# A change to a kernel

A Trainium2 kernel in raw Bass. Each change is traced through the code before it is run; then its result is given, and at the end why.

## The inputs

From the reference program:

~~~python
kernel_name = 'mk_gps_d2_gnn_r8_1a3e74'
~~~

The reference program's inputs, by name, type and shape:

~~~text
x: float32 [6250, 256]
src: int32 [200000]
dst: int32 [200000]
edge_weight: float32 [200000]
L0_gnn_Wq: float32 [256, 25]
L0_gnn_bq: float32 [25]
L0_gnn_Wk: float32 [256, 25]
L0_gnn_bk: float32 [25]
L0_mix_Wqkv: float32 [768, 256]
L0_mix_ln1_g: float32 [256]
L0_mix_ln1_b: float32 [256]
L0_mix_W1: float32 [256, 256]
L0_mix_b1: float32 [256]
L0_mix_W2: float32 [256, 256]
L0_mix_b2: float32 [256]
L0_mix_ln2_g: float32 [256]
L0_mix_ln2_b: float32 [256]
L0_ffn_attention_mask: float32 [8, 1, 1, 512]
L0_ffn_wr: float32 [256, 1]
L0_ffn_br: float32 [1]
L0_ffn_w1: float32 [256, 1024]
L0_ffn_b1: float32 [1024]
L0_ffn_w2: float32 [1024, 256]
L0_ffn_b2: float32 [256]
L1_gnn_W: float32 [256, 256]
L1_gnn_b: float32 [256]
L1_mix_Wq: float32 [256, 256]
L1_mix_Wk: float32 [256, 256]
L1_mix_Wv: float32 [256, 256]
L1_mix_Wm: float32 [256, 256]
L1_mix_W1: float32 [512, 512]
L1_mix_W2: float32 [512, 256]
L1_mix_g1: float32 [256]
L1_mix_b1: float32 [256]
L1_mix_g2: float32 [256]
L1_mix_b2: float32 [256]
L1_ffn_Wr: float32 [256, 8]
L1_ffn_br: float32 [8]
L1_ffn_W1: float32 [8, 256, 512]
L1_ffn_b1: float32 [8, 512]
L1_ffn_W2: float32 [8, 512, 256]
L1_ffn_b2: float32 [8, 256]
L1_ffn_gamma: float32 [256]
L1_ffn_beta: float32 [256]
~~~

## The kernel

This version passes the check below. Parts that the changes do not touch are left out, as marked.

~~~python
import concourse.bass as bass
from concourse import mybir
from contextlib import ExitStack
import numpy as np
F32 = mybir.dt.float32
I32 = mybir.dt.int32
BF16 = mybir.dt.bfloat16
U16 = mybir.dt.uint16
ALU = mybir.AluOpType
ACT = mybir.ActivationFunctionType
AX = mybir.AxisListType
P = 128
N, D, E = 6250, 256, 200000
KF = D // P
B = 125
NB = N // B
CH = 2
NC = NB // CH
TOK = CH * B
# ... lines 20 to 23 left out
EC = EP // P
# ... lines 25 to 32 left out
LN_EPS, ATT_EPS = 1e-5, 1e-6
TOPK = N // 2 - 1
SLOT = 17
# ... lines 36 to 38 left out
R, R_DVE = 5, 3
class Steps:
    def __init__(self, eng, sem):
        self.eng, self.sem, self.base, self.n = eng, sem, 0, 0
# ... lines 43 to 46 left out
    def mark(self, ins):
        ins.then_inc(self.sem, 1)
        self.n += 1
    def all(self):
        self.eng.wait_ge(self.sem, self.base + self.n)
# ... lines 52 to 55 left out
    def __init__(self, eng, times, steps=None, per=0):
        self.eng, self.times, self.steps, self.per = eng, times, steps, per
# ... lines 58 to 71 left out
def gps_kernel(nc, A, out):
    ctx = ExitStack()
    phase_sems = []
    def sem(name):
        held = nc.semaphore(name)
        phase_sems.append((held, held.__enter__()))
        return phase_sems[-1][1]
    def pool_dma_sem(name):
        return ctx.enter_context(nc.semaphore(name))
    def end_phase():
        with nc.Block() as block:
            @block.sync
            def _(sp):
                for _, s in phase_sems:
                    sp.sem_clear(s)
        while phase_sems:
            phase_sems.pop()[0].__exit__(None, None, None)
    def sb(c, name, shape, dt=F32):
        return c.enter_context(nc.sbuf_tensor(name, shape, dt))
    def pb(c, name, shape=(P, 512), dt=F32):
        return c.enter_context(nc.psum_tensor(name, list(shape), dt))
    def one(ap):
        return ap.rearrange("p a n -> p (a n)")
    def rows(dram):
        return dram.rearrange("(b p) d -> p b d", p=B)
    table0 = nc.dram_tensor("table0", [N, D + SMALL], F32).ap()
    table1 = nc.dram_tensor("table1", [N, D], F32).ap()
# ... lines 99 to 101 left out
    with ctx:
        ident = sb(ctx, "ident", [P, P])
        ones = sb(ctx, "ones", [P, P])
# ... lines 105 to 118 left out
        X = sb(ctx, "X", [B, NB, D])
        room = sb(ctx, "room", [P, NB, D])
        U = room[0:B, :, :]
# ... lines 122 to 134 left out
        cls, base, pace = piece(NB + 1), piece(NB + 1), piece(2)
        class Places:
            def __init__(self, dve, steps, blk, base, pos, posi, first, n):
                self.dve, self.st, self.cols, self.n = dve, steps, slice(first, first + n), n
                self.blk, self.base, self.pos, self.posi = blk, base, pos, posi
# ... lines 140 to 208 left out
                loaded = [sem(f"head_loaded_{n}") for n in ("dst", "src", "wgt")]
# ... lines 210 to 364 left out
                    def _(sp):
                        with sp.If(sp.value_load(fallen[0:1, 0:1], min_val=0, max_val=EP) > 0):
                            sp.wait_ge(pos_done, 1)
                            sp.dma_start(spill_pos[0], blki[:, :]).then_inc(stored, 16)
                            sp.wait_ge(stored, 16)
                            mv.sp(sp)
                    @block.gpsimd
                    def _(pool):
                        with pool.If(pool.value_load(fallen[0:1, 0:1], min_val=0, max_val=EP) > 0):
                            mv.pool(pool)
        class Mover:
            def __init__(self, name, which, at, turns, sent, before):
                self.which, self.at, self.turns = which, at, turns
                self.sent, self.before = sent, before
                if turns:
                    self.filled = [sem(f"{name}_filled{h}") for h in range(2)]
                    self.settled = sem(name + "_settled")
# ... lines 382 to 405 left out
        def mover(name, turns):
            mv = Mover(name, 1, moved[0], turns, sent, 8 * moved[0])
            moved[0] += 2 * SLOT * turns
            return mv
        def layer_norm(name, src, dst, affine=None, into=None, plus=None, turns=0):
            with ExitStack() as c:
                stats = sb(c, name + "_stats", [B, NB, 6])
                mean = sb(c, name + "_mean", [B, NB])
                half = sb(c, name + "_half", [B, NB])
                var = sb(c, name + "_var", [B, NB])
                rstd = sb(c, name + "_rstd", [B, NB])
                gain = sb(c, name + "_gain", [B, D])
                offset = sb(c, name + "_offset", [B, D])
                shift = sb(c, name + "_shift", [B, NB])
                own, var_done, sd_done, loaded, plus_done, shift_done, scaled = (
                    sem(name + x) for x in ("_own", "_var", "_sd", "_loaded", "_plus", "_shift", "_scaled"))
                mv = mover(name, turns)
                with nc.Block() as block:
                    @block.sync
                    def _(sp):
                        if affine:
                            sp.dma_start(gain[:, :], affine[0].partition_broadcast(B)).then_inc(loaded, 16)
                            sp.dma_start(offset[:, :], affine[1].partition_broadcast(B)).then_inc(loaded, 16)
                        mv.sp(sp)
# ... lines 430 to 445 left out
                    def _(act):
                        act.wait_ge(var_done, 1)
                        act.activation(rstd[:, :], var[:, :], ACT.Sqrt, bias=eps[0:B, 0:1]).then_inc(sd_done, 1)
                        if not affine:
                            act.wait_ge(shift_done, 1)
                            with loop(act, NB // R) as t:
                                for i in range(R_DVE, R):
                                    r = bass.ds(t * R + i, 1)
                                    act.activation(one(dst[0:B, r, :]), one(src[0:B, r, :]), ACT.Identity, bias=shift[:, r], scale=rstd[:, r])
                    @block.vector
                    def _(dve):
# ... lines 457 to 468 left out
                        dve.scalar_tensor_tensor(var[:, :], var[:, :], 1.0 / D, half[:, :], ALU.mult, ALU.add).then_inc(var_done, 1)
                        dve.wait_ge(sd_done, 1)
                        st(dve.reciprocal(rstd[:, :], rstd[:, :]))
                        if affine:
                            dve.wait_ge(loaded, 32)
                            with loop(dve, NB // R, st, R) as t:
# ... lines 475 to 479 left out
                                for i in range(R):
                                    r = bass.ds(t * R + i, 1)
                                    s = one(src[0:B, r, :])
                                    dve.scalar_tensor_tensor(s, s, rstd[:, r], offset[:, :], ALU.mult, ALU.add).then_inc(scaled, 1)
                        else:
                            dve.scalar_tensor_tensor(shift[:, :], mean[:, :], -1.0, rstd[:, :], ALU.mult, ALU.mult).then_inc(shift_done, 1)
                            with loop(dve, NB // R) as t:
                                for i in range(R_DVE):
# ... lines 488 to 493 stand in the diff
            xT = sb(c, name + "_xT", [P, n_src * KF, TOK])
            psT = [pb(c, f"{name}_psT{i}") for i in range(n_src)]
            staged, turned, xT_done = (sem(name + x) for x in ("_staged", "_turned", "_xT"))
            def stage_rows(act, k):
                for i, src in enumerate(srcs):
                    act.wait_ge(turned, k)
                    act.activation(stage[:, i, :, :], src[0:B, bass.ds(k * CH, CH), :], ACT.Copy).then_inc(staged, 1)
# ... lines 501 to 519 left out
            def act_chunks(act, rest):
                def chunk(k, end):
                    act.wait_ge(turned, k + 1)
                    for i in range(n_src):
                        act.activation(xT[:, i * KF:(i + 1) * KF, :].rearrange("p f t -> p (f t)"),
                                       psT[i][:, 0:KF * TOK], ACT.Copy).then_inc(xT_done, 1)
# ... lines 526 to 528 left out
                stage_rows(act, 0)
                with loop(act, NC - 1) as k:
# ... lines 531 to 537 stand in the diff
                w1 = [sb(c, f"{name}_w1_{e}", [P, nk, width]) for e in range(len(experts))]
                w2 = [sb(c, f"{name}_w2_{e}", [P, nf, D]) for e in range(len(experts))]
                b1 = [sb(c, f"{name}_b1_{e}", [P, nf]) for e in range(len(experts))]
                b2 = [sb(c, f"{name}_b2_{e}", [B, D]) for e in range(len(experts))]
                hT = sb(c, name + "_hT", [P, len(experts) * nf, TOK])
                tmp = sb(c, name + "_tmp", [B, CH, D])
                psH = [pb(c, f"{name}_psH{i}") for i in range(2)]
                psY = [pb(c, f"{name}_psY{e}") for e in range(len(experts))]
# ... lines 546 to 551 stand in the diff
                    def _(sp):
                        for e, w in enumerate(experts):
                            for dst, src in ((w1[e][:, :, :], w[0]), (b1[e][:, :], w[1]), (w2[e][:, :, :], w[2]), (b2[e][:, :], w[3])):
# ... lines 555 to 562 stand in the diff
                    @block.tensor
                    def _(pe):
                        pe.wait_ge(loaded, n_loads)
# ... lines 566 to 574 left out
                        def second(k):
                            pe.wait_ge(fin, k)
# ... lines 577 to 586 left out
                    def _(act):
                        act.wait_ge(loaded, n_loads)
# ... lines 589 to 595 left out
                    @block.vector
                    def _(dve):
# ... lines 598 to 612 stand in the diff
                with nc.Block() as block:
# ... lines 614 to 629 stand in the diff
                                for f in range(KF):
                                    last = pe.matmul(psY[0:B, b * D:(b + 1) * D], xT[:, f, b * B:(b + 1) * B], w[:, f, :],
# ... lines 632 to 635 left out
                    def _(act):
                        act_chunks(act, lambda k: None)
# ... lines 638 to 648 stand in the diff
                wkv = sb(c, name + "_wkv", [P, KF, 2 * D])
# ... lines 650 to 655 left out
                if edge:
# ... lines 657 to 660 left out
                    q_all = flat[:, 0:NB * SMALL].rearrange("p (b n) -> p b n", n=SMALL)
# ... lines 662 to 667 stand in the diff
                pos_own, pos_done = sem(name + "_pos_own"), sem(name + "_positions")
                qk_mm, qk_done, low_done = sem(name + "_qk_mm"), sem(name + "_qk"), sem(name + "_low")
                with nc.Block() as block:
                    @block.sync
                    def _(sp):
                        sp.dma_start(wkv[:, :, :], wkv_dram).then_inc(loaded, 16)
                        if edge:
# ... lines 675 to 691 stand in the diff
                    @block.tensor
                    def _(pe):
                        pe.wait_ge(loaded, n_loads)
                        pe.wait_ge(setup, 1)
                        def first(k):
# ... lines 697 to 701 left out
                            if edge:
                                for b in range(CH):
                                    o = psQ[0:B, b * 64:b * 64 + 2 * SMALL]
                                    pe.matmul(o, ones[0:1, 0:B], bqk[:, :], start=True, stop=False)
                                    for f in range(KF):
                                        pe.matmul(o, xT[:, f, b * B:(b + 1) * B], wqk[:, f, :], start=False, stop=(f == KF - 1))
                                for f in range(KF):
# ... lines 709 to 720 stand in the diff
                                                     v_sb[:, b, f, :], start=(b == 0), stop=(b == CH - 1))
# ... lines 722 to 724 left out
                    def _(act):
                        act.wait_ge(loaded, n_loads)
                        act.wait_ge(setup, 1)
                        def rest(k):
                            act.wait_ge(low_done, k + 1)
                            for b in range(CH):
                                act.activation(v_sb[:, b, :, 0:P], psKV[b][0:B, D:2 * D].rearrange("p (f d) -> p f d", f=KF),
                                               ACT.Copy).then_inc(v_done, 1)
                            act.activation(e_sb[:, :, :], e_sb[:, :, :], ACT.Exp).then_inc(e_done, 1)
                            if edge:
                                act.wait_ge(qk_mm, k + 1)
                                q = psQ[0:B, 0:64 * CH].rearrange("p (b n) -> p b n", b=CH)
                                act.activation(q_all[:, bass.ds(k * CH, CH), :], q[:, :, 0:SMALL], ACT.Tanh).then_inc(qk_done, 1)
# ... lines 738 to 744 stand in the diff
                        dve.memset(kvd[:, :, :], 0.0)
                        st(dve.memset(kva[:, :], 0.0))
                        dve.memset(v_sb[:, :, :, P:P + 1], 1.0).then_inc(setup, 1)
# ... lines 748 to 764 left out
                        dve.wait_ge(a_done, NC)
# ... lines 766 to 770 left out
                        if edge:
                            dve.wait_ge(qk_done, 3 * NC)
                            st(dve.tensor_tensor(k_all[:, :, :], k_all[:, :, :], q_all[:, :, :], ALU.mult))
# ... lines 774 to 786 stand in the diff
                    sem(name + x) for x in ("_loaded", "_q_mm", "_low", "_e", "_q", "_m_mm", "_fin", "_own"))
                mv = mover(name, turns)
                with nc.Block() as block:
# ... lines 790 to 802 stand in the diff
                                    last = pe.matmul(psQ[f][:, 0:TOK], wq[:, j, f * P:(f + 1) * P], xT[:, j, :],
                                                     start=(j == 0), stop=(j == KF - 1))
                            last.then_inc(q_mm, 1)
                        def second(k):
                            pe.wait_ge(q_done, k + 1)
                            pe.wait_ge(fin, k)
# ... lines 809 to 815 left out
                    def _(act):
                        def rest(k):
                            act.wait_ge(low_done, k + 1)
                            act.activation(e_sb[:, :, :], e_sb[:, :, :], ACT.Exp).then_inc(e_done, 1)
                        act_chunks(act, rest)
# ... lines 821 to 827 stand in the diff
                            last.then_inc(low_done, 1)
# ... lines 829 to 839 left out
                            for b in range(CH):
                                u = one(U[:, bass.ds(k * CH + b, 1), :])
# ... lines 842 to 851 stand in the diff
                "p (r s w) -> p r s w", r=RING, s=SUB)
            rows_t = XN[:, :, :].rearrange("p b d -> p (b d)")[:, 0:RING * SUB * width].rearrange(
                "p (r s w) -> p r s w", r=RING, s=SUB)
            rec_v = rec_d[which].rearrange("(g p s) w -> g p (s w)", p=P, s=SUB)
            group_ready = [sem(f"{name}_group{s}") for s in range(RING)]
            rec_ready = [sem(f"{name}_rec{s}") for s in range(RING)]
            got = [pool_dma_sem(f"{name}_got{s}") for s in range(RING)]
            arrived, used, settled = (sem(f"{name}_{x}") for x in ("arrived", "used", "settled"))
# ... lines 860 to 918 left out
        def edge_softmax(edge):
# ... lines 920 to 922 left out
            with ExitStack() as c:
# ... lines 924 to 951 left out
                    def _(dve):
                        dve.tensor_copy(U[:, :, :], XN[0:B, :, :])
                with nc.Block() as block:
                    @block.sync
                    def _(sp):
                        sp_part(sp)
                    @block.gpsimd
                    def _(pool):
                        pool_part(pool)
# ... lines 961 to 1051 left out
                    def _(dve):
# ... lines 1053 to 1078 left out
                        def add(t, s):
                            d = s % 2
                            b = dve.value_load(step_blk[0][0:1, bass.ds(step(t, s), 1)], min_val=0, max_val=NB - 1)
                            lb, ub = l[:, bass.ds(b, 1)], one(U[:, bass.ds(b, 1), :])
# ... lines 1083 to 1109 left out
        def edge_sums():
            name = "gcn"
            with ExitStack() as c:
# ... lines 1113 to 1116 left out
                rec_free = [sem(f"{name}_rec_free{s}") for s in range(RING)]
                rows_t, rec_ready, arrived, used, sp_part, pool_part, group_of, step_records, slot_of = edge_walk(
                    name, 1, table1, D, rec_t, rec_free)
# ... lines 1120 to 1129 stand in the diff
                    @block.gpsimd
                    def _(pool):
                        pool_part(pool)
                    @block.scalar
                    def _(act):
                        with loop(act, NS // RING) as t:
                            for s in range(RING):
                                step_records(act, t, s)
# ... lines 1138 to 1152 left out
                    def _(dve):
# ... lines 1154 to 1164 left out
                        def body(t, s):
                            d = s % 2
# ... lines 1167 to 1173 stand in the diff
                        weights(0, 0)
                        each_step(dve, st, RING, body)
        def route_rows(selw, turns):
            name = "topk"
            with ExitStack() as c:
# ... lines 1179 to 1190 left out
                loaded, own, cnt_done, sum_done, eq_done, rank_done = (
                    sem(f"{name}_{x}") for x in ("loaded", "own", "cnt", "sum", "eq", "rank"))
                mv = mover(name, turns)
# ... lines 1194 to 1196 left out
                    def _(sp):
                        sp.dma_start(wr[:, :], A["L0_ffn_wr"].partition_broadcast(B)).then_inc(loaded, 16)
                        sp.dma_start(br[:, :], A["L0_ffn_br"].partition_broadcast(B)).then_inc(loaded, 16)
                        mv.sp(sp)
                    @block.gpsimd
                    def _(pool):
                        mv.pool(pool)
                    @block.tensor
                    def _(pe):
                        with loop(pe, BITS + 2) as i:
                            pe.wait_ge(cnt_done, i + 1)
                            pe.matmul(ps[0:B, 0:1], ones[0:B, 0:B], cnt[:, :], start=True, stop=True).then_inc(sum_done, 1)
                        pe.wait_ge(eq_done, 1)
                        pe.matmul(ps[0:B, 64:64 + NB], lower[0:B, 0:B], eq[:, :], start=True, stop=True)
                        pe.matmul(ps[0:B, 128:128 + NB], ones[0:B, 0:B], eq[:, :], start=True, stop=True).then_inc(rank_done, 1)
# ... lines 1212 to 1253 left out
        def route_experts(topi, topw):
# ... lines 1255 to 1257 left out
            with ExitStack() as c:
# ... lines 1259 to 1265 left out
                loaded, own, col_done, mean_mm, mT_done, lg_mm, to_exp, exp_done, w_done, w_mm = (
                    sem(f"{name}_{x}") for x in ("loaded", "own", "col", "mean_mm", "mT", "lg_mm", "to_exp", "exp", "w", "w_mm"))
                with nc.Block() as block:
                    @block.sync
                    def _(sp):
                        sp.dma_start(wr[:, :, :], A["L1_ffn_Wr"]).then_inc(loaded, 16)
                        sp.dma_start(br[:, :], A["L1_ffn_br"]).then_inc(loaded, 16)
# ... lines 1273 to 1286 left out
                    def _(act):
                        for i in range(3):
                            act.wait_ge(to_exp, i + 1)
                            k = n_e if i < 2 else 2
                            act.activation(ex[:, 0:k], lg[:, 0:k], ACT.Exp).then_inc(exp_done, 1)
                    @block.vector
                    def _(dve):
# ... lines 1294 to 1318 left out
                        dve.wait_ge(w_mm, 1)
                        dve.tensor_copy(topw[:, :], ps3[0:B, 0:2])
        sort_edges()
        end_phase()
# ... lines 1323 to 1335 stand in the diff
                    "wqk": A["L0_gnn_Wqk"], "bqk": A["L0_gnn_bqk"], "bk": A["L0_gnn_bk"]}
# ... lines 1337 to 1350 stand in the diff
            own = sem("gat_end")
            mv = mover("gat_end", 0)
            with nc.Block() as block:
                @block.sync
                def _(sp):
                    mv.sp(sp)
                @block.gpsimd
                def _(pool):
                    mv.pool(pool)
                @block.vector
                def _(dve):
                    st = Steps(dve, own)
                    st(dve.reciprocal(edge["l"][:, :], edge["l"][:, :]))
                    with loop(dve, NB // R, st, R) as t:
                        for i in range(R):
                            r = bass.ds(t * R + i, 1)
                            st.mark(dve.scalar_tensor_tensor(one(X[:, r, :]), one(U[:, r, :]), edge["l"][:, r], one(X[:, r, :]), ALU.mult, ALU.add))
            end_phase()
        layer_norm("ln_d", X, XN, turns=2)
        end_phase()
        with ExitStack() as c0:
# ... lines 1372 to 1410 stand in the diff
        topi = sb(ctx, "topi", [1, 8], mybir.dt.uint32)
        topw = sb(ctx, "topw", [B, 2])
        route_experts(topi, topw)
        end_phase()
        bb = sb(ctx, "expert_bias", [B, D])
        held = {}
        def expert(name, shape):
            def load(sp, e):
                if e not in held:
# ... lines 1420 to 1447 stand in the diff
        return np.ascontiguousarray(w.reshape(-1, P, w.shape[-1]).transpose(1, 0, 2))
# ... lines 1449 to 1480 left out
def kernel(**inputs):
# ... lines 1482 to 1485 left out
    A = {n: nc.dram_tensor("in_" + n, v.shape, mybir.dt.from_np(v.dtype), kind="ExternalInput").ap() for n, v in arrays.items()}
# ... lines 1487 to 1490 left out
~~~

## The check

Each version is built for the chip and then run in the instruction-level simulator with its race detector on. The run must end, and the outputs must be finite and agree with the reference within bounds. A version can fail by a data race, a semaphore race, a deadlock, NaN or inf, wrong values, a read of memory that it has not written, or a refusal by the build. The simulator fills memory that was never written with NaN and refuses most reads of bytes that still belong to an earlier tile.

## Change 1, to the kernel above

~~~diff
--- before.py
+++ after.py
@@ -488,6 +488,35 @@
                                     r = bass.ds(t * R + i, 1)
                                     dve.tensor_scalar(one(dst[0:B, r, :]), one(src[0:B, r, :]), mean[:, r], rstd[:, r],
                                                       ALU.subtract, ALU.mult)
+        class RowNorm:
+            PER = 2 * CH + 14
+            def __init__(self, c, name):
+                self.stats = sb(c, name + "_stats", [B, CH, 6])
+                self.mv = sb(c, name + "_mv", [B, CH, 2])
+                self.var, self.sq = sb(c, name + "_var", [B, CH]), sb(c, name + "_sq", [B, CH])
+                self.half, self.guess = sb(c, name + "_half", [B, CH], I32), sb(c, name + "_guess", [B, CH], I32)
+                self.pace = sb(c, name + "_pace", [B, 2])
+                self.r = self.guess[:, :].bitcast(F32)
+            def of(self, dve, st, rows_of):
+                st.mark(dve.tensor_copy(self.pace[:, 0:1], ones[0:B, 0:1]))
+                for b in range(CH):
+                    st.mark(dve.bn_stats(self.stats[:, b, :], rows_of(b)))
+                st.all()
+                st.mark(dve.tensor_copy(self.pace[:, 1:2], ones[0:B, 0:1]))
+                for b in range(CH):
+                    st.mark(dve.bn_aggr(self.mv[:, b, :], self.stats[:, b, :]))
+                st.all()
+                st(dve.tensor_scalar(self.var[:, :], self.mv[:, :, 1], LN_EPS, None, ALU.add))
+                st(dve.tensor_scalar(self.half[:, :], self.var[:, :].bitcast(I32), 1, None, ALU.logical_shift_right))
+                st(dve.tensor_scalar(self.guess[:, :], self.half[:, :], -1.0, float(0x5f3759df), ALU.mult, ALU.add))
+                for _ in range(3):
+                    st(dve.scalar_tensor_tensor(self.sq[:, :], self.r, -0.5, self.r, ALU.mult, ALU.mult))
+                    st(dve.tensor_tensor(self.sq[:, :], self.sq[:, :], self.var[:, :], ALU.mult))
+                    st(dve.scalar_tensor_tensor(self.r, self.sq[:, :], 1.5, self.r, ALU.add, ALU.mult))
+            def mean(self, b):
+                return self.mv[:, b, 0:1]
+            def rstd(self, b):
+                return self.guess[:, b:b + 1].bitcast(F32)
         def transposed(c, name, srcs):
             n_src = len(srcs)
             stage = sb(c, name + "_stage", [B, n_src, CH, D])
@@ -531,7 +560,7 @@
                     chunk(k, False)
                 chunk(NC - 1, True)
             return xT, pe_chunks, act_chunks
-        def mlp(name, srcs, experts, width, func, per, final, setup=None, turns=0):
+        def mlp(name, srcs, experts, width, func, per, final, setup=None, turns=0, extra=(), store=None):
             nk, nf = KF * len(srcs), width // P
             with ExitStack() as c:
                 xT, pe_chunks, act_chunks = transposed(c, name, srcs)
@@ -546,6 +575,9 @@
                 loaded, h_mm, h_done, y_mm, fin, own = (
                     sem(name + x) for x in ("_loaded", "_h_mm", "_h", "_y_mm", "_fin", "_own"))
                 total = len(experts) * nf
+                done = sem(name + "_done")
+                norm = RowNorm(c, name + "_norm")
+                held_rows = [sb(c, f"{name}_row{i}", [B, D]) for i in range(len(extra))]
                 mv = mover(name, turns)
                 with nc.Block() as block:
                     @block.sync
@@ -555,8 +587,12 @@
                                 if src is not None:
                                     src = src(sp, e) if callable(src) else src
                                     sp.dma_start(dst, src).then_inc(loaded, 16)
+                        for dst, src in zip(held_rows, extra):
+                            sp.dma_start(dst[:, :], src.partition_broadcast(B)).then_inc(loaded, 16)
                         mv.sp(sp)
-                    n_loads = 16 * sum(x is not None for w in experts for x in w)
+                        if store:
+                            store(sp, done)
+                    n_loads = 16 * (len(extra) + sum(x is not None for w in experts for x in w))
                     @block.gpsimd
                     def _(pool):
                         mv.pool(pool)
@@ -598,15 +634,17 @@
                         st = Steps(dve, own)
                         dve.wait_ge(loaded, n_loads)
                         if setup:
-                            setup(dve, st, b2)
+                            setup(dve, st, b2, held_rows)
                         with loop(dve, NC, st, per) as k:
                             dve.wait_ge(y_mm, k + 1)
-                            final(dve, st, k, [p[0:B, :].rearrange("p (b d) -> p b d", b=CH) for p in psY], b2, tmp).then_inc(fin, 1)
-        def linear(name, src, w_dram, bias, per, final, turns=0):
+                            last = final(dve, st, k, [p[0:B, :].rearrange("p (b d) -> p b d", b=CH) for p in psY], b2, tmp, fin, norm, held_rows)
+                            last.then_inc(done, 1)
+        def linear_norm(name, src, w_dram, affine, turns=0):
             with ExitStack() as c:
                 xT, pe_chunks, act_chunks = transposed(c, name, [src])
                 w = sb(c, name + "_w", [P, KF, D])
-                b2 = sb(c, name + "_b", [B, D])
+                gain, offset = sb(c, name + "_gain", [B, D]), sb(c, name + "_offset", [B, D])
+                norm = RowNorm(c, name + "_norm")
                 psY = pb(c, name + "_psY")
                 loaded, y_mm, fin, own = (sem(name + x) for x in ("_loaded", "_y_mm", "_fin", "_own"))
                 mv = mover(name, turns)
@@ -614,16 +652,15 @@
                     @block.sync
                     def _(sp):
                         sp.dma_start(w[:, :, :], w_dram).then_inc(loaded, 16)
-                        if bias is not None:
-                            sp.dma_start(b2[:, :], bias.partition_broadcast(B)).then_inc(loaded, 16)
+                        sp.dma_start(gain[:, :], affine[0].partition_broadcast(B)).then_inc(loaded, 16)
+                        sp.dma_start(offset[:, :], affine[1].partition_broadcast(B)).then_inc(loaded, 16)
                         mv.sp(sp)
-                    n_loads = 32 if bias is not None else 16
                     @block.gpsimd
                     def _(pool):
                         mv.pool(pool)
                     @block.tensor
                     def _(pe):
-                        pe.wait_ge(loaded, n_loads)
+                        pe.wait_ge(loaded, 48)
                         def first(k):
                             pe.wait_ge(fin, k)
                             for b in range(CH):
@@ -638,11 +675,22 @@
                     @block.vector
                     def _(dve):
                         st = Steps(dve, own)
-                        dve.wait_ge(loaded, n_loads)
-                        with loop(dve, NC, st, per) as k:
+                        dve.wait_ge(loaded, 48)
+                        with loop(dve, NC, st, norm.PER + 2 * CH - 1) as k:
                             dve.wait_ge(y_mm, k + 1)
-                            final(dve, st, k, psY[0:B, :].rearrange("p (b d) -> p b d", b=CH), b2).then_inc(fin, 1)
-        def attention_sums(c0, name, wkv_dram, edge=None, table=None, turns=0):
+                            norm.of(dve, st, lambda b: psY[0:B, b * D:(b + 1) * D])
+                            for b in range(CH):
+                                last = dve.scalar_tensor_tensor(one(U[:, bass.ds(k * CH + b, 1), :]), psY[0:B, b * D:(b + 1) * D], norm.mean(b),
+                                                                gain[:, :], ALU.subtract, ALU.mult)
+                                if b < CH - 1:
+                                    st.mark(last)
+                            last.then_inc(fin, 1)
+                            dve.wait_ge(fin, k + 1)
+                            for b in range(CH):
+                                u = one(U[:, bass.ds(k * CH + b, 1), :])
+                                st.mark(dve.scalar_tensor_tensor(u, u, norm.rstd(b), offset[:, :], ALU.mult, ALU.add))
+                            st.all()
+        def attention_sums(c0, name, wkv_dram, edge=None, table=None, turns=0, proj=None):
             kvd = sb(c0, name + "_kvd", [P, KF, P + HH])
             with ExitStack() as c:
                 xT, pe_chunks, act_chunks = transposed(c, name, [XN])
@@ -662,6 +710,11 @@
                     k_all = flat[:, NB * SMALL:2 * NB * SMALL].rearrange("p (b n) -> p b n", n=SMALL)
                     psQ = pb(c, name + "_psQ")
                     psK = pb(c, name + "_psK")
+                if proj is not None:
+                    wp = sb(c, name + "_wp", [P, KF, D])
+                    prod = sb(c, name + "_prod", [B, CH, D])
+                    psW = pb(c, name + "_psW")
+                    w_mm, w_out, w_stored = (sem(name + x) for x in ("_w_mm", "_w_out", "_w_stored"))
                 loaded, kv_mm, e_done, k_done, v_done, a_mm, a_done, own, stored, setup = (
                     sem(name + x) for x in ("_loaded", "_kv_mm", "_e", "_k", "_v", "_a_mm", "_a", "_own", "_stored", "_setup"))
                 mv = mover(name, turns)
@@ -675,17 +728,21 @@
                             sp.dma_start(wqk[:, :, :], edge["wqk"]).then_inc(loaded, 16)
                             sp.dma_start(bqk[:, :], edge["bqk"]).then_inc(loaded, 16)
                             sp.dma_start(bk[:, :], edge["bk"]).then_inc(loaded, 16)
-                        for i in range(5):
-                            n = NB // 5
-                            sp.dma_start(rows(table)[:, i * n:(i + 1) * n, 0:D], XN[0:B, i * n:(i + 1) * n, :]).then_inc(stored, 16)
+                        if proj is not None:
+                            sp.dma_start(wp[:, :, :], proj).then_inc(loaded, 16)
+                        else:
+                            for i in range(5):
+                                n = NB // 5
+                                sp.dma_start(rows(table)[:, i * n:(i + 1) * n, 0:D], XN[0:B, i * n:(i + 1) * n, :]).then_inc(stored, 16)
                         mv.sp(sp)
                         if edge:
                             sp.wait_ge(pos_done, 1)
                             sp.dma_start(spill_pos[1][:, HEAD_COLS:EC], posi[:, HEAD_COLS:EC]).then_inc(stored, 16)
                             sp.wait_ge(qk_done, 3 * NC)
                             sp.dma_start(rows(table)[:, :, D:D + SMALL], q_all[:, :, :]).then_inc(stored, 16)
-                        sp.wait_ge(stored, 16 * (7 if edge else 5))
-                    n_loads = 64 if edge else 16
+                        if edge:
+                            sp.wait_ge(stored, 112)
+                    n_loads = 64 if edge else 32
                     @block.gpsimd
                     def _(pool):
                         mv.pool(pool)
@@ -709,12 +766,21 @@
                                     last = pe.matmul(psK[0:SMALL, 0:TOK], wqk[:, f, SMALL:2 * SMALL], xT[:, f, :],
                                                      start=(f == 0), stop=(f == KF - 1))
                                 last.then_inc(qk_mm, 1)
+                            if proj is not None:
+                                pe.wait_ge(w_out, k)
+                                for b in range(CH):
+                                    for f in range(KF):
+                                        last = pe.matmul(psW[0:B, b * D:(b + 1) * D], xT[:, f, b * B:(b + 1) * B], wp[:, f, :],
+                                                         start=(f == 0), stop=(f == KF - 1))
+                                last.then_inc(w_mm, 1)
                         def second(k):
                             pe.wait_ge(k_done, k + 1)
                             pe.wait_ge(v_done, k * CH + CH)
                             pe.wait_ge(a_done, k)
                             if edge:
                                 pe.wait_ge(qk_done, 3 * k + 3)
+                            if proj is not None:
+                                pe.wait_ge(w_out, k + 1)
                             for f in range(KF):
                                 for b in range(CH):
                                     last = pe.matmul(psA[:, f * (P + 1):(f + 1) * (P + 1)], k_sb[:, b, f * P:(f + 1) * P],
@@ -738,7 +804,15 @@
                                 act.activation(k_all[:, bass.ds(k * CH, CH), :], q[:, :, SMALL:2 * SMALL], ACT.Copy).then_inc(qk_done, 1)
                                 act.activation(edge["kT"][:, bass.ds(k * CH, CH), :], psK[0:SMALL, 0:TOK].rearrange("p (b n) -> p b n", b=CH),
                                                ACT.Identity, bias=bk[:, 0:1]).then_inc(qk_done, 1)
+                            if proj is not None:
+                                act.wait_ge(w_mm, k + 1)
+                                act.wait_ge(w_stored, k * 16)
+                                act.activation(prod[:, :, :], psW[0:B, :].rearrange("p (b d) -> p b d", b=CH), ACT.Copy).then_inc(w_out, 1)
+                                act.wait_ge(w_out, k + 1)
+                                act.dma_start(rows(table)[:, bass.ds(k * CH, CH), :], prod[:, :, :]).then_inc(w_stored, 16)
                         act_chunks(act, rest)
+                        if proj is not None:
+                            act.wait_ge(w_stored, 16 * NC)
                     @block.vector
                     def _(dve):
                         st = Steps(dve, own)
@@ -774,13 +848,16 @@
                             dve.tensor_reduce(edge["m"][:, :], k_all[:, :, :], AX.X, ALU.add)
                             dve.memset(edge["l"][:, :], 1.0)
             return kvd
-        def attention_rows(name, wq_dram, kvd, residual, turns=0):
+        def attention_rows(name, wq_dram, kvd, affine=None, turns=0):
             with ExitStack() as c:
                 xT, pe_chunks, act_chunks = transposed(c, name, [XN])
                 wq = sb(c, name + "_wq", [P, KF, D])
                 e_sb = sb(c, name + "_e", [P, KF, TOK])
                 qT = sb(c, name + "_qT", [P, KF, TOK])
                 z = sb(c, name + "_z", [B, CH, HEADS])
+                if affine:
+                    gain, offset = sb(c, name + "_gain", [B, D]), sb(c, name + "_offset", [B, D])
+                    norm = RowNorm(c, name + "_norm")
                 psQ = [pb(c, f"{name}_psQ{i}") for i in range(KF)]
                 psM = [pb(c, f"{name}_psM{i}") for i in range(CH)]
                 loaded, q_mm, low_done, e_done, q_done, m_mm, fin, own = (
@@ -790,13 +867,17 @@
                     @block.sync
                     def _(sp):
                         sp.dma_start(wq[:, :, :], wq_dram).then_inc(loaded, 16)
+                        if affine:
+                            sp.dma_start(gain[:, :], affine[0].partition_broadcast(B)).then_inc(loaded, 16)
+                            sp.dma_start(offset[:, :], affine[1].partition_broadcast(B)).then_inc(loaded, 16)
                         mv.sp(sp)
+                    n_loads = 48 if affine else 16
                     @block.gpsimd
                     def _(pool):
                         mv.pool(pool)
                     @block.tensor
                     def _(pe):
-                        pe.wait_ge(loaded, 16)
+                        pe.wait_ge(loaded, n_loads)
                         def first(k):
                             for f in range(KF):
                                 for j in range(KF):
@@ -821,7 +902,8 @@
                     @block.vector
                     def _(dve):
                         st = Steps(dve, own)
-                        with loop(dve, NC, st, 2 + CH if residual else 2) as k:
+                        dve.wait_ge(loaded, n_loads)
+                        with loop(dve, NC, st, 2 + 3 * CH - 1 + norm.PER + 1 if affine else 2) as k:
                             dve.wait_ge(q_mm, k + 1)
                             for f in range(KF):
                                 last = dve.tensor_scalar(e_sb[:, f, :], psQ[f][:, 0:TOK], 0.0, None, ALU.min)
@@ -842,10 +924,23 @@
                                 n = dve.tensor_tensor(u.rearrange("p (f h d) -> p f h d", f=KF, h=HH),
                                                       msg[b][:, :, 0:P].rearrange("p f (h d) -> p f h d", h=HH),
                                                       z[:, b, :].rearrange("p (f h) -> p f h", f=KF).unsqueeze(3).broadcast_to([B, KF, HH, HD]), ALU.mult)
-                                if residual:
-                                    st(n)
-                                    n = dve.tensor_tensor(u, u, one(XN[0:B, bass.ds(k * CH + b, 1), :]), ALU.add)
+                                if b < CH - 1 and affine:
+                                    st.mark(n)
                             n.then_inc(fin, 1)
+                            if affine:
+                                dve.wait_ge(fin, k + 1)
+                                u = U[:, bass.ds(k * CH, CH), :]
+                                st.all()
+                                st(dve.tensor_tensor(u, u, XN[0:B, bass.ds(k * CH, CH), :], ALU.add))
+                                norm.of(dve, st, lambda b: one(U[:, bass.ds(k * CH + b, 1), :]))
+                                for b in range(CH):
+                                    u = one(U[:, bass.ds(k * CH + b, 1), :])
+                                    st.mark(dve.scalar_tensor_tensor(u, u, norm.mean(b), gain[:, :], ALU.subtract, ALU.mult))
+                                st.all()
+                                for b in range(CH):
+                                    u = one(U[:, bass.ds(k * CH + b, 1), :])
+                                    st.mark(dve.scalar_tensor_tensor(u, u, norm.rstd(b), offset[:, :], ALU.mult, ALU.add))
+                                st.all()
         def edge_walk(name, which, table, width, rec_t, rec_free):
             T = NG // RING
             rec_g = XN[:, :, :].rearrange("p b d -> p (b d)")[:, NB * D - RING * SUB * RW:NB * D].rearrange(
@@ -1120,10 +1215,6 @@
                 own = sem(name + "_own")
                 added = [sem(f"{name}_added{i}") for i in range(2)]
                 with nc.Block() as block:
-                    @block.vector
-                    def _(dve):
-                        dve.memset(U[:, :, :], 0.0)
-                with nc.Block() as block:
                     @block.sync
                     def _(sp):
                         sp_part(sp)
@@ -1167,7 +1258,7 @@
                             if near(t, s, 1):
                                 weights(*near(t, s, 1))
                             b = dve.value_load(step_blk[1][0:1, bass.ds(t * RING + s, 1)], min_val=0, max_val=NB - 1)
-                            ub = one(U[:, bass.ds(b, 1), :])
+                            ub = one(X[:, bass.ds(b, 1), :])
                             dve.wait_ge(used, t * RING + s + 1)
                             dve.wait_ge(added[1 - d], t * (RING // 2) + (s + 1) // 2)
                             dve.tensor_tensor(ub, ub, psE[d][0:B, 0:D], ALU.add).then_inc(added[d], 1)
@@ -1323,13 +1414,27 @@
         XN = sb(ctx, "XN", [P, NB, D])
         def blk(k, b):
             return bass.ds(k * CH + b, 1)
-        def bias_and_self(dve, st, k, ys, b2, tmp):
-            st(dve.tensor_tensor(tmp[:, :, :], ys[0], b2[0][:, :].unsqueeze(1).broadcast_to([B, CH, D]), ALU.add))
-            u = U[:, bass.ds(k * CH, CH), :]
-            return dve.tensor_tensor(u, u, tmp[:, :, :], ALU.add)
-        def plain(dve, st, k, ys, b2, tmp):
-            return dve.tensor_copy(U[:, bass.ds(k * CH, CH), :], ys[0])
-        layer_norm("ln_a", X, XN)
+        def scaled(dve, st, norm, dst, src_of, gain, offset, freed=None):
+            for b in range(CH):
+                last = dve.scalar_tensor_tensor(dst[:, b, :], src_of(b), norm.mean(b), gain[:, :], ALU.subtract, ALU.mult)
+                if b < CH - 1 or freed is None:
+                    st.mark(last)
+            if freed is not None:
+                last.then_inc(freed[0], 1)
+                dve.wait_ge(freed[0], freed[1])
+            st.all()
+            for b in range(CH):
+                st.mark(dve.scalar_tensor_tensor(dst[:, b, :], dst[:, b, :], norm.rstd(b), offset[:, :], ALU.mult, ALU.add))
+            st.all()
+        def twice_normed(dve, st, k, ys, b2, tmp, fin, norm, held):
+            dve.tensor_tensor(tmp[:, :, :], ys[0], b2[0][:, :].unsqueeze(1).broadcast_to([B, CH, D]), ALU.add).then_inc(fin, 1)
+            dve.wait_ge(fin, k + 1)
+            st(dve.tensor_tensor(tmp[:, :, :], tmp[:, :, :], U[:, bass.ds(k * CH, CH), :], ALU.add))
+            norm.of(dve, st, lambda b: tmp[:, b, :])
+            scaled(dve, st, norm, tmp, lambda b: tmp[:, b, :], held[0], held[1])
+            x = X[:, bass.ds(k * CH, CH), :]
+            return dve.tensor_tensor(x, x, tmp[:, :, :], ALU.add)
+        layer_norm("ln_a", X, XN, turns=1)
         end_phase()
         with ExitStack() as c0:
             edge = {"kT": sb(c0, "edge_kT", [SMALL, NB, B]), "m": sb(c0, "edge_m", [B, NB]), "l": sb(c0, "edge_l", [B, NB]),
@@ -1337,14 +1442,10 @@
             with ExitStack() as c1:
                 kvd = attention_sums(c1, "sums0", A["L0_mix_Wkv"], edge, table0, turns=6)
                 end_phase()
-                attention_rows("att0", A["L0_mix_Wq"], kvd, True, turns=3)
+                attention_rows("att0", A["L0_mix_Wq"], kvd, (A["L0_mix_ln1_g"], A["L0_mix_ln1_b"]), turns=4)
                 end_phase()
-            layer_norm("ln_b", U, U, affine=(A["L0_mix_ln1_g"], A["L0_mix_ln1_b"]), turns=0)
-            end_phase()
             mlp("mix0", [U], [(A["L0_mix_W1"], A["L0_mix_b1"], A["L0_mix_W2"], A["L0_mix_b2"].partition_broadcast(B))],
-                D, ACT.Gelu, 1, bias_and_self, turns=4)
-            end_phase()
-            layer_norm("ln_c", U, U, affine=(A["L0_mix_ln2_g"], A["L0_mix_ln2_b"]), into=X, turns=1)
+                D, ACT.Gelu, RowNorm.PER + 1 + 2 * CH, twice_normed, turns=5, extra=(A["L0_mix_ln2_g"], A["L0_mix_ln2_b"]))
             end_phase()
             edge_softmax(edge)
             end_phase()
@@ -1372,39 +1473,43 @@
             selw = sb(c0, "selw", [B, NB])
             route_rows(selw, turns=2)
             end_phase()
-            def weighted(dve, st, k, ys, b2, tmp):
-                st(dve.tensor_tensor(tmp[:, :, :], ys[0], b2[0][:, :].unsqueeze(1).broadcast_to([B, CH, D]), ALU.add))
+            def weighted(dve, st, k, ys, b2, tmp, fin, norm, held):
+                dve.tensor_tensor(tmp[:, :, :], ys[0], b2[0][:, :].unsqueeze(1).broadcast_to([B, CH, D]), ALU.add).then_inc(fin, 1)
+                dve.wait_ge(fin, k + 1)
                 for b in range(CH):
-                    st(dve.scalar_tensor_tensor(tmp[:, b, :], tmp[:, b, :], selw[:, blk(k, b)], one(XN[0:B, blk(k, b), :]), ALU.mult, ALU.add))
+                    st.mark(dve.scalar_tensor_tensor(tmp[:, b, :], tmp[:, b, :], selw[:, blk(k, b)], one(XN[0:B, blk(k, b), :]), ALU.mult, ALU.add))
+                st.all()
                 x = X[:, bass.ds(k * CH, CH), :]
-                return dve.tensor_tensor(x, x, tmp[:, :, :], ALU.add)
+                st(dve.tensor_tensor(x, x, tmp[:, :, :], ALU.add))
+                norm.of(dve, st, lambda b: one(X[:, blk(k, b), :]))
+                for b in range(CH):
+                    last = dve.tensor_scalar(one(XN[0:B, blk(k, b), :]), one(X[:, blk(k, b), :]), norm.mean(b), norm.rstd(b), ALU.subtract, ALU.mult)
+                    if b < CH - 1:
+                        st.mark(last)
+                return last
             mlp("ffn0", [XN], [(A["L0_ffn_w1"], A["L0_ffn_b1"], A["L0_ffn_w2"], A["L0_ffn_b2"].partition_broadcast(B))],
-                4 * D, ACT.Gelu_apprx_tanh, 1 + CH, weighted, turns=10)
+                4 * D, ACT.Gelu_apprx_tanh, RowNorm.PER + 2 * CH, weighted, turns=9)
             end_phase()
-        layer_norm("ln_e", X, XN, turns=1)
+        with ExitStack() as c1:
+            kvd = attention_sums(c1, "sums1", A["L1_mix_Wkv"], None, table1, turns=5, proj=A["L1_gnn_W"])
+            end_phase()
+            attention_rows("att1", A["L1_mix_Wq"], kvd, turns=3)
+            end_phase()
+        linear_norm("merge", U, A["L1_mix_Wm"], (A["L1_mix_g1"], A["L1_mix_b1"]), turns=3)
         end_phase()
-        with ExitStack() as c1:
-            kvd = attention_sums(c1, "sums1", A["L1_mix_Wkv"], None, table1, turns=4)
-            end_phase()
-            attention_rows("att1", A["L1_mix_Wq"], kvd, False, turns=3)
-            end_phase()
-        linear("merge", U, A["L1_mix_Wm"], None, 0, lambda dve, st, k, y, b: dve.tensor_copy(U[:, bass.ds(k * CH, CH), :], y),
-               turns=2)
-        end_phase()
-        layer_norm("ln_f", U, U, affine=(A["L1_mix_g1"], A["L1_mix_b1"]), turns=2)
-        end_phase()
-        mlp("mix1", [XN, U], [(A["L1_mix_W1"], None, A["L1_mix_W2"], None)], 2 * D, ACT.Relu, 0, plain, turns=6)
-        end_phase()
-        layer_norm("ln_g", U, U, affine=(A["L1_mix_g2"], A["L1_mix_b2"]), into=X, plus=XN, turns=0)
+        def bias_too(dve, st, b2, held):
+            st(dve.tensor_tensor(held[1][:, :], held[1][:, :], held[2][:, :], ALU.add))
+        def into_x(dve, st, k, ys, b2, tmp, fin, norm, held):
+            x = X[:, bass.ds(k * CH, CH), :]
+            norm.of(dve, st, lambda b: ys[0][:, b, :])
+            scaled(dve, st, norm, tmp, lambda b: ys[0][:, b, :], held[0], held[1], (fin, k + 1))
+            st(dve.tensor_tensor(x, x, XN[0:B, bass.ds(k * CH, CH), :], ALU.add))
+            return dve.tensor_tensor(x, x, tmp[:, :, :], ALU.add)
+        mlp("mix1", [XN, U], [(A["L1_mix_W1"], None, A["L1_mix_W2"], None)], 2 * D, ACT.Relu, RowNorm.PER + 2 * CH, into_x, turns=6,
+            setup=bias_too, extra=(A["L1_mix_g2"], A["L1_mix_b2"], A["L1_gnn_b"]))
         end_phase()
         assert moved[0] == EC, moved
         edge_sums()
-        end_phase()
-        def into_x(dve, st, k, y, b2):
-            x = X[:, bass.ds(k * CH, CH), :]
-            st(dve.tensor_tensor(x, x, y, ALU.add))
-            return dve.tensor_tensor(x, x, b2[:, :].unsqueeze(1).broadcast_to([B, CH, D]), ALU.add)
-        linear("gcn_w", U, A["L1_gnn_W"], A["L1_gnn_b"], 1, into_x)
         end_phase()
         layer_norm("ln_h", X, XN)
         end_phase()
@@ -1420,28 +1525,29 @@
                     held[e] = sp.value_load(topi[0:1, e:e + 1], min_val=0, max_val=7)
                 return shape(A[name][bass.ds(held[e], 1)])
             return load
-        def both_biases(dve, st, b2):
+        def both_biases(dve, st, b2, held):
             st(dve.tensor_scalar(bb[:, :], b2[0][:, :], topw[:, 0:1], None, ALU.mult))
             st(dve.scalar_tensor_tensor(bb[:, :], b2[1][:, :], topw[:, 1:2], bb[:, :], ALU.mult, ALU.add))
-        def mixed(dve, st, k, ys, b2, tmp):
-            xn, u = XN[0:B, bass.ds(k * CH, CH), :], U[:, bass.ds(k * CH, CH), :]
-            st(dve.scalar_tensor_tensor(tmp[:, :, :], ys[0], topw[:, 0:1], xn, ALU.mult, ALU.add))
-            st(dve.scalar_tensor_tensor(tmp[:, :, :], ys[1], topw[:, 1:2], tmp[:, :, :], ALU.mult, ALU.add))
-            return dve.tensor_tensor(u, tmp[:, :, :], bb[:, :].unsqueeze(1).broadcast_to([B, CH, D]), ALU.add)
+        def mixed(dve, st, k, ys, b2, tmp, fin, norm, held):
+            st(dve.scalar_tensor_tensor(tmp[:, :, :], ys[0], topw[:, 0:1], XN[0:B, bass.ds(k * CH, CH), :], ALU.mult, ALU.add))
+            dve.scalar_tensor_tensor(tmp[:, :, :], ys[1], topw[:, 1:2], tmp[:, :, :], ALU.mult, ALU.add).then_inc(fin, 1)
+            dve.wait_ge(fin, k + 1)
+            st(dve.tensor_tensor(tmp[:, :, :], tmp[:, :, :], bb[:, :].unsqueeze(1).broadcast_to([B, CH, D]), ALU.add))
+            norm.of(dve, st, lambda b: tmp[:, b, :])
+            scaled(dve, st, norm, tmp, lambda b: tmp[:, b, :], held[0], held[1])
+            x = X[:, bass.ds(k * CH, CH), :]
+            return dve.tensor_tensor(x, x, tmp[:, :, :], ALU.add)
+        s_out = pool_dma_sem("out_written")
+        def written(sp, done):
+            with loop(sp, NC) as k:
+                sp.wait_ge(done, k + 1)
+                sp.dma_start(rows(out)[:, bass.ds(k * CH, CH), :], X[:, bass.ds(k * CH, CH), :]).then_inc(s_out, 16)
+            sp.wait_ge(s_out, 16 * NC)
         spec = (expert("L1_ffn_W1", lambda a: a.rearrange("e p k f -> (e p) k f")), expert("L1_ffn_b1", lambda a: a.rearrange("e p f -> (e p) f")),
                 expert("L1_ffn_W2", lambda a: a.rearrange("e p f d -> (e p) f d")), expert("L1_ffn_b2", lambda a: a.rearrange("e d -> (e d)").partition_broadcast(B)))
-        mlp("ffn1", [XN], [spec, spec], 2 * D, ACT.Gelu, 2, mixed, setup=both_biases)
+        mlp("ffn1", [XN], [spec, spec], 2 * D, ACT.Gelu, RowNorm.PER + 2 + 2 * CH, mixed, setup=both_biases,
+            extra=(A["L1_ffn_gamma"], A["L1_ffn_beta"]), store=written)
         end_phase()
-        layer_norm("ln_i", U, U, affine=(A["L1_ffn_gamma"], A["L1_ffn_beta"]), into=X)
-        end_phase()
-        s_out = sem("out_written")
-        with nc.Block() as block:
-            @block.sync
-            def _(sp):
-                for i in range(5):
-                    n = NB // 5
-                    sp.dma_start(rows(out)[:, i * n:(i + 1) * n, :], X[:, i * n:(i + 1) * n, :]).then_inc(s_out, 16)
-                sp.wait_ge(s_out, 80)
 def lay_out(inputs):
     a = {k: np.asarray(v) for k, v in inputs.items()}
     def halves(w):
~~~

### Trace

1. The hunks in order.
 - `RowNorm`: new stats, mv, var, sq, half, guess and pace tiles, and a Newton inverse root on DVE.
 - `mlp`: new `done`, `norm`, `held_rows`, `extra`, `store`; `fin` moves inside `final`.
 - `linear_norm` replaces `linear`: gain, offset, 48 loads, U rewritten in place.
 - `attention_sums`: `proj`, wp, prod, bank psW, and semaphores `w_mm`, `w_out`, `w_stored`.
 - `attention_rows`: residual and norm fused on U.
 - `edge_sums`: the U memset is gone and sums go into X.
 - Driver: new finals, changed turns, `ln_b`, `ln_c`, `ln_e`, `ln_f`, `ln_g`, `ln_i`, `gcn_w` and the output block removed.

2. Do the step counts agree? CH = 2, so `PER = 2 * CH + 14` is 18. `of` has 2 pace marks, 2 bn_stats, 2 bn_aggr, 3 `st` calls and 3 × 3 in the Newton loop: 18.
 - linear_norm adds 1 + 2, against `2 * CH - 1` = 3.
 - attention_rows with affine keeps its 2, adds 1 mark, 1 add, 18, 2 and 2: 26. The formula gives 2 + 6 - 1 + 18 + 1 = 26.
 - twice_normed: 1 + 18 + 4 = 23, declared 23.
 - weighted: 2 + 1 + 18 + 1 = 22, declared 22.
 - into_x: 18 + 1 + 2 + 1 = 22, declared 22.
 - mixed: 1 + 1 + 18 + 4 = 24, declared 24.
 No returned instruction is marked as well, so each carries one increment.

3. RowNorm dependencies. The Trainium skill's VectorE page says the DRAIN does not make a same-engine read-after-write safe. bn_aggr reads stats after `st.all()`, and var reads mv after another `st.all()`. Each later link is an `st(...)`, and the last one precedes use of `rstd`. For trip k+1, could bn_stats overwrite stats still being read? The bn_aggr readers of trip k were awaited. bn_aggr may follow the previous trip's reader of mv, but several awaited instructions separate them: every final except weighted also awaits those readers. In weighted the unmarked last reader is followed in trip k+1 by awaited marks on the in-order DVE queue, so it has finished.

4. Is the root correct? half is the bits of var shifted by one, and guess is magic minus half in fp32. The rounding is about 64 to 128 integer units, negligible to a seed. Then `sq = -0.5*r*r`, times var, plus 1.5, times r: Newton's step, three times. With LN_EPS added, var is positive. The int32 tiles are written before their F32 views are read. The shift has int32 in and out, and the arithmetic that follows is a separate instruction.

5. `fin` in mlp, trip 0: PE's `pe.wait_ge(fin, k)` passes at 0. DVE waits y_mm ≥ 1, reads psY, increments fin to 1 and waits for 1. At trip 12 the wait is for 13, at trip 24 for 25. into_x reads psY in bn_stats and in both `scaled` instructions; fin rides on the second of these, behind the first in the strict FIFO. mixed reads ys[0] in an awaited instruction and ys[1] in the one that carries fin. PE therefore cannot rewrite a bank early. Is tmp overwritten while the last `X += tmp` reads it? The overwriting instruction sits behind that reader in DVE's queue, and only the reader's output, X rows of chunk k, is left unawaited; the next trip touches X rows of chunk k+1.

6. weighted writes XN chunk k while ACT stages XN. Staging of k precedes its transpose, h and y_mm ≥ k+1, which DVE waited on; ACT may be reading a later chunk, other rows. For trip 24 the rows are 48 and 49. No overlap.

7. linear_norm: 3 loads are 48, matching both waits. psY is read by bn_stats and two scalar_tensor_tensor instructions, one PSUM input each. The second increments fin; DVE waits fin k+1, and the later `norm.of` `st.all()` covers marks of the next trip. But the in-place rstd pass reads row b=0, which was only marked. Is it awaited? `dve.wait_ge(fin, k + 1)` is met by the following instruction on the same FIFO; with completion in that order, row 0 has landed, and another Vector instruction stood between. The page's measurement says one intervening DVE op removes the stale read: row 0's reader has row 1's writer between it and row 0's writer. Row 1's writer is the one fin names. This closes.

8. attention_rows: b=0 is marked and b=1 carries fin; both `dve.wait_ge(fin, k + 1)` and `st.all()` stand before U is read. The add is XN chunk k, both SBUF at partition 0, then norm. gain and offset are loaded because DVE waits `n_loads` = 48; without affine it waits 16. PE still frees psM at fin, after both msg reads.

9. attention_sums with proj. Loads: wkv and wp, 32; `n_loads` is 32. Trip 0: PE waits w_out ≥ 0, writes psW in two groups of two matmuls, each group ending before the next `start`, and w_mm becomes 1. ACT waits w_mm ≥ 1 and w_stored ≥ 0, writes prod, waits w_out ≥ 1, and issues the DMA. Trip 1: PE waits w_out ≥ 1; ACT waits w_stored ≥ 16 before rewriting prod. Trip 24 waits 384, and the end waits 400. Only one DMA on w_stored is in flight, so the skill's shared-semaphore warning does not bite. Is there a cycle? second(k) waits w_out k+1, which needs w_mm k+1 from first(k) and low_done from first(k)'s kv matmuls through DVE; neither needs second(k). xT is not rewritten by ACT before w_mm k+1, since rest(k) waits for it. Banks: psT, two psKV, psA and psW stay within 8.

10. Removed waits: the `stored` wait goes for the non-edge case together with its five DMAs. The edge case keeps 7 × 16 = 112. table1 is complete through `act.wait_ge(w_stored, 16 * NC)`.

11. The algebra. table1 now holds XN·W, so the weighted sums are already projected, and they go onto X. bias_too folds `L1_gnn_b` into offset once, awaited before the loop. X gets XN and tmp, as `plus=XN` did. X is defined before edge_sums, so no memset is needed; each `ub` update keeps its `added` wait. ln_e's result is produced by weighted.

12. Output: SP waits done ≥ k+1, then reads X rows 2k and 2k+1 while DVE writes later ones. s_out ends at 25 × 16 = 400 and is only awaited in full. It is entered when no phase semaphore is held.

13. Turns. Before: 6+3+4+1+2+2+10+1+4+3+2+2+6 = 46. After: 1+6+4+5+2+2+9+5+3+3+6 = 46, so `moved[0] == EC` holds as before. Turn 0 now runs in ln_a. Its inputs had to be ready when sums0 started, as `mv.sp(sp)` preceded `pos_done` there, and ln_a produced none of them. sums0 now covers columns 34 to 237 rather than 0 to 203 before positions from HEAD_COLS on exist. The value of HEAD_COLS and the body of Mover are left out; this stays open and is not a finding.

14. Space. mix0 grows by two 1024-byte rows and small tiles. sums1 gains 2048 + 2048 bytes, but edge_kT (25,000 bytes) is not live there. The full total cannot be formed.

15. Nothing printed fails. The riskiest new access is the prod/psW path to table1, closed by `act.wait_ge(w_stored, k * 16)` and `act.wait_ge(w_out, k + 1)`. The remaining doubt is HEAD_COLS against column 238. The forecast is a pass.

Verdict before the run: it passes the check (chance of passing: 77 in 100).

### Result

The version failed with a data race.

~~~text
RaceCondition: Single-core race (core 0)
WRITE(mix0_tmp) without proper synchronization with prior op READ(mix0_tmp) which is DVE instruction #1657, but this WRITE is only synchronized with DVE instructions through #1656.
Prior Instruction I-2522 : DVE TensorTensor out=[dt.float32@X_set:R[DVE_tmp_2523][[12800, 125], [1, 512]]] in=[dt.float32@X_set:R[DVE_tmp_2523][[12800, 125], [1, 512]], dt.float32@mix0_tmp_set:[[512, 125], [1, 512]]] op=AluOpType.add  update:S[mix0_done]++1
Current Instruction I-2436 : DVE TensorTensor wait:S[mix0_y_mm]>=R[DVE_tmp_2433] out=[dt.float32@mix0_tmp_set:[[512, 125], [1, 512]]] in=[dt.float32@mix0_psY0_set:[[512, 125], [1, 512]], dt.float32@mix0_b2_0_set:[[256, 125], [0, 2], [1, 256]]] op=AluOpType.add  update:S[mix0_fin]++1
~~~

## Trying a fix

Step 5 met this overwrite and excused it by queue order. In the message, I-2522, the `x` add returned by `twice_normed`, is reader #1657; the last `st.all()` of `scaled` reaches only #1656. I-2436, the next trip's write of `mix0_tmp`, awaits PE alone. `mixed` repeats the slip; one wait on `done` in `mlp` mends both.

~~~diff
--- before.py
+++ after.py
@@ -638,4 +638,5 @@
                         with loop(dve, NC, st, per) as k:
                             dve.wait_ge(y_mm, k + 1)
+                            dve.wait_ge(done, k)
                             last = final(dve, st, k, [p[0:B, :].rearrange("p (b d) -> p b d", b=CH) for p in psY], b2, tmp, fin, norm, held_rows)
                             last.then_inc(done, 1)
~~~

Trip k now starts its final only after `done` has reached k, so the previous add has finished reading `tmp`. Trip 0 waits for 0 and trip 24 for 24, each already owed by DVE itself, so no cycle arises. Step counts and space stay as they are. The remaining risk lies in phases this run never reached, such as `linear_norm`, the `psW` path and the store beside `ffn1`; a pass is likely. Chance of passing: 83 in 100.

The patched version passed the check.

The patched version passes, so the wait on `done` cures the reported fault, and the phases behind `mix0` pass as well; it was not run on a chip. The wait stands in `mlp`, so `weighted` and `into_x` get it too, though awaited steps already cover their `tmp`. There it adds an order that those two finals do not need. A wait in `twice_normed` and `mixed` alone would do; no run tested that.

## Why change 1 failed

The rule comes from the message: the detector requires a wait that covers the earlier reader, and DVE issue order alone does not count. Before the change the reader of `tmp` carried `fin`; PE's `pe.wait_ge(fin, k)` stood before the second matmuls, so DVE's wait on `y_mm`, which the left-out rest of `second` is taken to raise, covered it.

For the chip, the Trainium skill's VectorE page says that the next op does not start until the pipe empties, but also that a next op which is not held starts earlier. Its measured stale data are reads after writes, while this pair is a write after a read. No run here was on a chip, so harm to a chip is unclear.

The trace in hindsight. Step 5 reached the exact pair and closed it wrongly: "The overwriting instruction sits behind that reader in DVE's queue". Issue order was taken as completion order. The same step is wrong that only the reader's output is left unawaited, since its read of `tmp` is unawaited too, and "Nothing printed fails" in step 15 falls with it. Step 3 is different: in `weighted` the last reader of `mv` also carries only `done`, but the next trip awaits later DVE instructions, through `fin` and `st.all()`, before it rewrites `mv`. Nothing in the run faults that step.

Listing which semaphore the last instruction of `final` carries, and who waits on it, would have shown `done` awaited only by `store`, while `fin` had moved to an earlier instruction.

Step 7 rested partly on "one intervening DVE op removes the stale read", a measurement about the chip and not a wait. In `linear_norm` the b = 0 row is marked through `st`, but no `st.all()` stands between that mark and the read of `u`, only `dve.wait_ge(fin, k + 1)` for b = 1. The patched version keeps those lines, so the check accepts them: likely a wait for a later DVE completion covers earlier ones.

To carry over. When a loop's release semaphore is moved from the last instruction to an earlier one, list every tile that the last instruction still reads or writes and find the wait that covers that access before the next trip's first conflicting access to the tile; queue order on the Vector engine does not satisfy this race detector.
